# A change to a kernel

A Trainium2 kernel in raw Bass. Each change is traced through the code before it is run; then its result is given, and at the end why.

## The inputs

From the reference program:

~~~python
kernel_name = 'mk_xattn_ffn_d1_seqx_r4_7cbf67'
~~~

The reference program's inputs, by name, type and shape:

~~~text
x: float32 [32, 256, 256]
ctx_1024: float32 [32, 256, 256]
L0_xattn_Wq1: float32 [256, 512]
L0_xattn_Wk1: float32 [256, 512]
L0_xattn_Wv1: float32 [256, 512]
L0_xattn_Wq2: float32 [256, 512]
L0_xattn_Wk2: float32 [256, 512]
L0_xattn_Wv2: float32 [256, 512]
L0_xattn_alpha_attn: float32 []
L0_xattn_Wout: float32 [512, 256]
L0_xattn_bout: float32 [256]
L0_ffn_gate_w: float32 [16, 256]
L0_ffn_w1: float32 [16, 256, 128]
L0_ffn_w3: float32 [16, 256, 128]
L0_ffn_w2: float32 [16, 128, 256]
~~~

## The kernel

This version passes the check below. Parts that the changes do not touch are left out, as marked.

~~~python
from contextlib import ExitStack
import concourse.bass as bass
from concourse import mybir
F32 = mybir.dt.float32
F32R = mybir.dt.float32r
U32 = mybir.dt.uint32
I32 = mybir.dt.int32
BF16 = mybir.dt.bfloat16
ALU = mybir.AluOpType
ACT = mybir.ActivationFunctionType
AX = mybir.AxisListType
P = 128
TOP_K = 4
EPS = 1e-5
HEAD_DIM = 64
def wait_alone(eng, sem, count):
    eng.wait_ge(sem, count)
    eng.nop(nofuse=True)
def flat(ap):
    names = " ".join("abcd"[:len(ap.shape) - 1])
    return ap.rearrange(f"p {names} -> p ({names})")
def spread(ap, axis, shape):
    return ap.unsqueeze(axis).to_broadcast(shape)
def wait(eng, sem, count):
    if isinstance(count, int) and count <= 0:
        return
    eng.wait_ge(sem, count)
def xattn_moe_kernel(nc, x, ctx, Wq1, Wk1, Wv1, Wq2, Wk2, Wv2, alpha_attn, Wout, bout,
                     gate_w, w1, w3, w2, out):
    B, S, D = x.shape
    INNER = Wq1.shape[1]
    E, _, I = w1.shape
    KT = D // P
    ST = S // P
    PAIRS = INNER // P
    STEPS = 2 * PAIRS
    PROJS = 6 * INNER * KT // 512
    SCALE = HEAD_DIM ** -0.5
    TOKENS = B * S
    TT = TOKENS // P
    REGION = TOKENS + P
    ROW = D + 4
    TILES = TOKENS * TOP_K // P + E
    DUMP = TOKENS * TOP_K
    GROUPS = TILES // 2
    LOADS = 8
    TC = -(-TILES // P)
    assert S == 2 * P and D == 2 * P and INNER == 4 * P and I == P and B >= 4 and B % 4 == 0
    assert GROUPS % LOADS == 0 and GROUPS >= 3 * LOADS
    ROUTER_STEPS = 19
    x_rows = nc.dram_tensor("x_rows", [E * REGION + E * P, ROW], F32, kind="Internal").ap()
    y_rows = nc.dram_tensor("y_rows", [DUMP + 2 * E * P, D], F32, kind="Internal").ap()
    mid_rows = nc.dram_tensor("mid_rows", [TOKENS, D], F32, kind="Internal").ap()
    tile_table = nc.dram_tensor("tile_table", [2, TC * P], I32, kind="Internal").ap()
    with ExitStack() as stack:
        def sb(name, shape, dt=F32, stack=stack):
            return stack.enter_context(nc.sbuf_tensor(name, shape, dt))
        def ps(name, shape, dt=F32, stack=stack):
            return stack.enter_context(nc.psum_tensor(name, shape, dt))
        def sem(name):
            return stack.enter_context(nc.semaphore(name))
        PROJ = [Wq2, Wk2, Wv2, Wk1, Wq1, Wv1]
        wgu = [sb("wgu_hi", [P, E, KT, 2, I], F32R), sb("wgu_lo", [P, E, KT, 2, I], F32R)]
# ... lines 64 to 66 left out
        bias = sb("bias", [P, D])
# ... lines 68 to 70 left out
        before = sb("before", [P, P], BF16)
# ... lines 72 to 78 left out
        base = sb("base", [P, E])
        target = sb("target", [P, ST, TOP_K])
        table_row = sb("table_row", [1, 2, TC * P], I32)
        steps128 = sb("steps128", [P, TT])
        tri = sb("tri", [P, E, E])
        tile_no = sb("tile_no", [P, TC])
        with ExitStack() as a:
            wp = [sb("wp_hi", [P, 6, KT, INNER], F32R, a), sb("wp_lo", [P, 6, KT, INNER], F32R, a)]
            gate_rows = sb("gate_rows", [E, D], stack=a)
# ... lines 88 to 95 left out
            attnT = sb("attnT", [P, PAIRS, S], stack=a)
            moeT = [sb("moeT_hi", [P, KT, S], F32R, a), sb("moeT_lo", [P, KT, S], F32R, a)]
            routed = sb("routed", [P, ST, TOP_K, ROW], stack=a)
            pad_target = sb("pad_target", [P, 2 * E], I32, a)
            small = lambda name, shape, dt=F32: sb(name, shape, dt, a)
            mx, nmx, sums, inv, rec = ([small(f"{n}{i}", [P, 4]) for i in range(2)]
                                       for n in ("mx", "nmx", "sums", "inv", "rec"))
# ... lines 103 to 120 left out
        with ExitStack() as later:
# ... lines 122 to 129 left out
            y_out = [sb(f"y_out{i}", [P, 2, D], stack=later) for i in range(4)]
            plan = lambda name, shape, dt=F32: sb(name, shape, dt, later)
            count = plan("count", [P, E])
            over = plan("over", [P, E, TT])
            ntiles = plan("ntiles", [P, E])
            trin = plan("trin", [P, E, E])
            ends = plan("ends", [P, E])
            past = plan("past", [P, TC, E])
# ... lines 138 to 152 left out
        p_gu = ps("p_gu", [P, 2, 2, 2 * I])
        p_at = ps("p_at", [P, 2, 512])
        p_y = ps("p_y", [P, 2, 2, D])
        sems = {}
        def new(*names):
            for n in names:
                sems[n] = sem(n)
            return [sems[n] for n in names] if len(names) > 1 else sems[names[0]]
        piece_in = [sem(f"piece_in{i}") for i in range(4)]
        const_in, x_landed, ctx_landed, mid_stored, rows_sent, pads_sent = new(
            "const_in", "x_landed", "ctx_landed", "mid_stored", "rows_sent", "pads_sent")
        table_out, table_in = new("table_out", "table_in")
        xg_in = [sem(f"xg_in{i}") for i in range(LOADS)]
        y_sent = [sem(f"y_sent{i}") for i in range(4)]
        y_back = [sem(f"y_back{i}") for i in range(4)]
        out_stored = [sem(f"out_stored{i}") for i in range(4)]
        consts_set, al_set, piece_hi, piece_lo, gate_t, gate_hi, gate_lo = new(
            "consts_set", "al_set", "piece_hi", "piece_lo", "gate_t", "gate_hi", "gate_lo")
# ... lines 171 to 182 left out
        xg_t, xgT_hi, xgT_lo, gu_done, tanh_done, gate_step, act_set, act_t, actT_hi, actT_lo, down_done, y_set = new(
            "xg_t", "xgT_hi_set", "xgT_lo_set", "gu_done", "tanh_done", "gate_step", "act_set", "act_t",
            "actT_hi_set", "actT_lo_set", "down_done", "y_set")
# ... lines 186 to 202 left out
        DOWN = E // 4
# ... lines 204 to 209 left out
        EARLY = len(pieces) - DOWN
# ... lines 211 to 216 left out
        N_CONST = 4
        block = stack.enter_context(nc.Block())
        def stage_a(eng, body):
            body(0, True, False)
            body(1, True, True)
            with eng.Fori(2, B) as b:
                body(b, True, True)
            body(B, False, True)
        def stage_b(eng, body, before=0, after=3):
            for j in range(-before, LOADS):
                body(j, j % LOADS)
            with eng.Fori(1, GROUPS // LOADS - 1) as q:
                for r in range(LOADS):
                    body(LOADS * q + r, r)
            for j in range(GROUPS - LOADS, GROUPS + after):
                body(j, j % LOADS)
        def exists(j):
            return not isinstance(j, int) or 0 <= j < GROUPS
        @block.sync
        def _(sp):
            sp.dma_start(rows[:, :, :], ctx_dram[0]).then_inc(ctx_landed, 16)
            sp.dma_start(x_in[:, :, :], x_dram[0]).then_inc(x_landed, 16)
            sp.dma_start(gate_rows[:, :], gate_w).then_inc(const_in, 16)
            sp.dma_start(wout[:, :, :], Wout.rearrange("(c p) n -> p c n", p=P)).then_inc(const_in, 16)
            sp.dma_start(bias[:, :], bout.rearrange("(a n) -> a n", a=1).to_broadcast([P, D])).then_inc(const_in, 16)
            sp.dma_start(al[:, 0:1], alpha_attn.rearrange("(a n) -> a n", a=1).to_broadcast([P, 1])).then_inc(const_in, 16)
            def load_piece(n):
                for dst, src in pieces[n][0]:
                    sp.dma_start(dst, src).then_inc(piece_in[n % 4], 16)
            for n in range(EARLY):
                if n >= 4:
                    sp.wait_ge(piece_hi, n - 3)
                    sp.wait_ge(piece_lo, min(n - 3, EARLY - DOWN))
                load_piece(n)
            def pad(row, n):
                sp.dma_start(x_rows[bass.ds(row, P), 0:D], bias[:, :]).then_inc(pads_sent, 16)
                sp.dma_start(x_rows[bass.ds(row, P), D:D + 1].bitcast(I32), pad_target[:, n:n + 1],
                             allow_slow_non_contiguous=True).then_inc(pads_sent, 16)
            sp.wait_ge(const_in, 16 * N_CONST)
            sp.wait_ge(consts_set, 7)
            for e in range(E):
                pad((E * REGION) + e * P, E + e)
            def iteration(b, load, store):
                if load:
                    sp.wait_ge(x_t, b + 1)
                    sp.dma_start(rows[:, :, :], ctx_dram[b + 1]).then_inc(ctx_landed, 16)
                if store:
                    sp.wait_ge(mid_set, b)
                    sp.dma_start(mid_dram[b - 1], x_mid[:, :, :]).then_inc(mid_stored, 16)
                if load:
                    sp.wait_ge(ln1_set, b + 1)
                    sp.wait_ge(x_res_set, b + 1)
                    sp.dma_start(x_in[:, :, :], x_dram[b + 1]).then_inc(x_landed, 16)
            iteration(0, True, False)
            with sp.Fori(1, B - 1) as b:
# ... lines 272 to 274 left out
            for n in range(EARLY, EARLY + DOWN):
                load_piece(n)
            iteration(B, False, True)
            sp.wait_ge(plan_step, 13)
            for e in range(E):
                row = sp.value_load(base_i[0:1, e:e + 1], min_val=e * REGION, max_val=e * REGION + TOKENS)
                pad(row, e)
            sp.wait_ge(plan_step, 15)
            sp.dma_start(tile_table.rearrange("v (c p) -> p v c", p=P), table[:, :, :],
                         allow_slow_non_contiguous=True).then_inc(table_out, 16)
            sp.wait_ge(table_out, 16)
            sp.dma_start(table_row[:, :, :], tile_table.rearrange("(a v) n -> a v n", a=1)).then_inc(table_in, 16)
            sp.wait_ge(table_in, 16)
            sp.wait_ge(pads_sent, 16 * 4 * E)
            sp.wait_ge(rows_sent, 16 * ST * TOP_K * B)
            sp.wait_ge(mid_stored, 16 * B)
            def load_group(row_pair, r):
                for i in range(2):
                    row = sp.value_load(table_row[0:1, 0, bass.ds(row_pair + i, 1)], min_val=0, max_val=E * REGION + (E - 1) * P)
                    sp.dma_start(xg[r][:, i, 0:D + 1], x_rows[bass.ds(row, P), 0:D + 1]).then_inc(xg_in[r], 16)
            for r in range(LOADS):
                load_group(2 * r, r)
            with sp.Fori(1, GROUPS // LOADS) as q:
                for r in range(LOADS):
                    wait_alone(sp, xg_t, LOADS * (q - 1) + r + 1)
                    sp.wait_ge(y_sent[r % 4], 32 * (2 * q + r // 4 - 1))
                    load_group(2 * LOADS * q + 2 * r, r)
            for i in range(4):
                sp.wait_ge(y_sent[i], 32 * (GROUPS // 4))
            for r in range(4):
                sp.dma_start(y_in[r][:, :, :, :], y_dram[r]).then_inc(y_back[r], 16)
                sp.dma_start(z[r][:, :, :], mid_dram[r]).then_inc(y_back[r], 16)
            if B > 4:
# ... lines 308 to 313 left out
        def _(pool):
            for t in (ident, before, ones, routed):
                v = t[tuple([slice(None)] * len(t.shape))]
                pool.memset(v, 1.0 if t is ones or t is before else 0.0).then_inc(consts_set, 1)
            pool.wait_ge(consts_set, 4)
            pool.affine_select(out=ident[:, :], in_=ident[:, :], compare_op=ALU.not_equal, fill=1.0,
                               base=0, pattern=[[-1, P]], channel_multiplier=1).then_inc(consts_set, 1)
            pool.affine_select(out=before[:, :], in_=before[:, :], compare_op=ALU.is_gt, fill=0.0,
                               base=0, pattern=[[1, P]], channel_multiplier=-1).then_inc(consts_set, 1)
            pool.iota(pad_target[:, :], [[P, 2 * E]], base=DUMP, channel_multiplier=1).then_inc(consts_set, 1)
            pool.memset(mhalf[:, :], -0.5).then_inc(consts_set, 1)
            for t, pattern, start, mult in (
                    (expert[:, :], [[1, E]], 0, 0),
                    (region[:, :], [[REGION, E]], 0, 0),
                    (base[:, :], [[REGION, E]], 0, 0),
                    (target[:, :, :], [[P * TOP_K, ST], [1, TOP_K]], 0, TOP_K),
                    (steps128[:, :], [[P, TT]], 0, 0),
                    (tri[:, :, :], [[1, E], [-1, E]], 0, 0),
                    (tile_no[:, :], [[P, TC]], 0, 1)):
                pool.iota(t, pattern, base=start, channel_multiplier=mult,
                          allow_small_or_imprecise_dtypes=True).then_inc(consts_set, 1)
            pool.wait_ge(const_in, 16 * N_CONST)
            def rsqrt(n):
                pool.wait_ge(ve_set, n)
                pool.tensor_tensor(rstd[:, :], ve[:, :], mhalf[:, :], ALU.pow).then_inc(rstd_set, 1)
            def send(i):
                t, k = i // TOP_K, i % TOP_K
                pool.indirect_dma_start(x_rows, bass.IndirectOffsetOnAxis(ap=slot_i[:, t, k:k + 1], axis=0),
                                        routed[:, t, k, :], None).then_inc(rows_sent, 16)
            def normalise(b, u):
                pool.wait_ge(rec_set, STEPS * b + u + 1)
                pr, rc = probs[u % 2], rec[u % 2]
                pool.tensor_tensor(pr[:, 0, 0, :], pr[:, 0, 0, :], rc[:, 0:1].to_broadcast([P, S]),
                                   ALU.mult).then_inc(normed_p, 1)
                pool.tensor_scalar(pr[:, 0, 1, :], pr[:, 0, 1, :], rc[:, 1:2], None, ALU.mult).then_inc(normed_p, 1)
            def iteration(b, cur, prev):
                if cur:
                    rsqrt(norm1(b))
                if prev:
                    rsqrt(norm2(b, cur))
                if cur:
                    wait(pool, mid_set, b)
                    pool.wait_ge(x_landed, 16 * (b + 1))
                    pool.tensor_tensor(x_res[:, :, :], x_in[:, :, :], spread(bias[:, :], 1, [P, ST, D]),
                                       ALU.add).then_inc(x_res_set, 1)
                    for u in range(STEPS):
                        normalise(b, u)
                        if prev and u >= 2:
                            if u == 2:
                                wait_alone(pool, router_step, ROUTER_STEPS * b)
                                wait_alone(pool, copies_set, b)
                            for i in {6: (4, 5), 7: (6, 7)}.get(u, (u - 2,)):
                                send(i)
                elif prev:
                    pool.wait_ge(router_step, ROUTER_STEPS * b)
                    pool.wait_ge(copies_set, b)
                    for i in range(ST * TOP_K):
                        send(i)
# ... lines 372 to 381 left out
        def _(act):
# ... lines 383 to 410 left out
            def iteration(b, cur, prev):
                pb = b - 1
                if cur:
                    act.wait_ge(ctx_t, b + 1)
                    wait(act, proj_done, PROJS * b)
                    act.copy(flat(rowsT[0][:, :, :]), p_x[:, :]).then_inc(rowsT_hi, 1)
                if prev:
                    probsT_out(pb, STEPS - 2)
                    attn_evac(pb, PAIRS - 2)
                if cur:
                    proj_evac(b, 0, flat(qT[0][:, 0:2, :]))
                if prev:
                    probsT_out(pb, STEPS - 1)
                if cur:
                    proj_evac(b, 1, flat(qT[0][:, 2:4, :]))
                if prev:
                    attn_evac(pb, PAIRS - 1)
                if cur:
                    proj_evac(b, 2, flat(kT[1][:, 0:2, :]))
                    proj_evac(b, 3, flat(kT[1][:, 2:4, :]))
                    proj_evac(b, 4, val[1][:, 0, :])
                    proj_evac(b, 5, val[1][:, 1, :])
                    act.wait_ge(x_t, b + 1)
                    act.copy(flat(rowsT[0][:, :, :]), p_pt[:, 0, :]).then_inc(rowsT_hi, 1)
                    proj_evac(b, 6, flat(kT[0][:, 0:2, :]))
                    proj_evac(b, 7, flat(kT[0][:, 2:4, :]))
                    proj_evac(b, 8, flat(qT[1][:, 0:2, :]))
                if prev:
                    act.wait_ge(moe_t, pb + 1)
                    wait(act, logits_done, pb)
                    act.copy(flat(moeT[0][:, :, :]), p_pt[:, 1, :]).then_inc(moeT_hi, 1)
                if cur:
                    proj_evac(b, 9, flat(qT[1][:, 2:4, :]))
                    proj_evac(b, 10, val[0][:, 0, :])
                if prev:
                    act.wait_ge(logits_read, pb + 1)
                    wait(act, router_step, ROUTER_STEPS * pb)
                    act.activation(pexp[:, :, :], lexp[:, :, :], ACT.Exp).then_inc(router_exp, 1)
                if cur:
                    proj_evac(b, 11, val[0][:, 1, :])
                    for u in range(STEPS):
                        if u >= 2:
                            probsT_out(b, u - 2)
                        exps(b, u)
                        if u >= 4 and u % 2 == 0:
                            attn_evac(b, u // 2 - 2)
            stage_a(act, iteration)
            def group(j, r):
                if exists(j + 1):
                    i = (r + 1) % 2
                    act.wait_ge(xg_t, j + 2)
                    wait(act, gu_done, j)
                    act.copy(flat(xgT[i][0][:, :, :, :]), flat(p_xt[:, i, :, :, :])).then_inc(xgT_hi, 1)
                if exists(j):
                    i = r % 2
                    act.wait_ge(gu_done, j + 1)
                    wait(act, act_t, j - 1)
                    act.activation(gated[i][:, :, :], p_gu[:, i, :, 0:I], ACT.Tanh, scale=0.5).then_inc(tanh_done, 1)
                if exists(j - 1):
                    i = (r + 1) % 2
                    act.wait_ge(act_t, j)
                    wait(act, down_done, j - 2)
                    act.copy(flat(actT[i][0][:, :, :]), p_at[:, i, 0:2 * P]).then_inc(actT_hi, 1)
                if exists(j - 2):
                    i = r % 2
                    act.wait_ge(down_done, j - 1)
                    o = (r + 2) % 4
                    wait(act, y_sent[o], 8 * (j - 2 - o))
                    act.copy(flat(y_out[o][:, :, :]), flat(p_y[:, i, :, :])).then_inc(y_set, 1)
            stage_b(act, group, before=1, after=2)
            for r in range(4):
                act.wait_ge(z_step, ST * TOP_K * (r + 1))
                act.dma_start(out_dram[r], z[r][:, :, :]).then_inc(out_stored[r], 16)
# ... lines 484 to 491 left out
        def _(dve):
            dve.wait_ge(al_set, 1)
            dve.tensor_scalar(alphas[:, 0:1], al[:, 1:2], 0.5, 0.5, ALU.mult, ALU.add).then_inc(al_set, 1)
            dve.tensor_scalar(alphas[:, 1:2], al[:, 1:2], -0.5, 0.5, ALU.mult, ALU.add).then_inc(al_set, 1)
            for n in range(EARLY - DOWN):
                dve.wait_ge(piece_hi, n + 1)
                hi, lo = pieces[n][1]
                dve.tensor_tensor(lo, slot[n % 4], hi.bitcast(F32), ALU.subtract).then_inc(piece_lo, 1)
            dve.wait_ge(gate_hi, 1)
            dve.tensor_tensor(flat(wgate[1][:, :, :]), p_x[:, 0:KT * E], flat(wgate[0][:, :, :]).bitcast(F32),
                              ALU.subtract).then_inc(gate_lo, 1)
            dve.wait_ge(consts_set, 15)
            def probsT_out(b, u):
                dve.wait_ge(pt_done, 2 * (STEPS * b + u) + 2)
                wait(dve, av_done, STEPS * b + u)
                dve.tensor_copy(flat(probsT[:, 1, :, :]), p_pt[:, 1, :]).then_inc(pt_out_b, 1)
            def layer_norm(n, src, dst, done):
                for t in range(ST):
                    last = dve.bn_stats(stats[:, t, :], src[:, t, :])
# ... lines 511 to 515 left out
                dve.wait_ge(mv_set, n)
                dve.tensor_scalar(ve[:, :], mv[:, :, 1], EPS, None, ALU.add).then_inc(ve_set, 1)
                dve.wait_ge(rstd_set, n)
                for t in range(ST):
# ... lines 520 to 522 left out
            def router(m):
                step = ROUTER_STEPS * m
                TE = [P, ST, TOP_K, E]
# ... lines 526 to 552 left out
            def route(m):
                step = ROUTER_STEPS * m
                TE = [P, ST, TOP_K, E]
# ... lines 556 to 590 left out
            def iteration(b, cur, prev):
                pb = b - 1
                if cur:
                    dve.wait_ge(rowsT_hi, 2 * b + 1)
                    wait(dve, proj_done, PROJS * b)
                    dve.tensor_tensor(flat(rowsT[1][:, :, :]), p_x[:, :],
                                      flat(rowsT[0][:, :, :]).bitcast(F32), ALU.subtract).then_inc(rowsT_lo, 1)
                if prev:
                    probsT_out(pb, STEPS - 2)
                    probsT_out(pb, STEPS - 1)
                if cur:
                    dve.wait_ge(x_landed, 16 * (b + 1))
                    dve.wait_ge(ctx_t, b + 1)
                    layer_norm(norm1(b), x_in, lambda t: rows[:, t, :], ln1_set)
                    dve.wait_ge(rowsT_hi, 2 * b + 2)
                    dve.wait_ge(proj_done, PROJS * b + 6)
                    dve.tensor_tensor(flat(rowsT[1][:, :, :]), p_pt[:, 0, :],
                                      flat(rowsT[0][:, :, :]).bitcast(F32), ALU.subtract).then_inc(rowsT_lo, 1)
                if prev:
                    dve.wait_ge(outp_done, pb + 1)
                    dve.wait_ge(x_res_set, pb + 1)
                    wait(dve, mid_stored, 16 * pb)
                    dve.tensor_tensor(flat(x_mid[:, :, :]), p_av[:, :], flat(x_res[:, :, :]),
                                      ALU.add).then_inc(mid_set, 1)
                    dve.wait_ge(mid_set, pb + 1)
                    wait(dve, rows_sent, 16 * ST * TOP_K * pb)
                    layer_norm(norm2(b, cur), x_mid, lambda t: routed[:, t, 0, 0:D], ln2_set)
                    dve.wait_ge(moeT_hi, pb + 1)
                    wait(dve, logits_done, pb)
                    dve.tensor_tensor(flat(moeT[1][:, :, :]), p_pt[:, 1, :],
                                      flat(moeT[0][:, :, :]).bitcast(F32), ALU.subtract).then_inc(moeT_lo, 1)
                    router(pb)
                if prev and not cur:
                    route(pb)
                for u in range(STEPS if cur else 0):
                    row_max(b, u)
                    if u:
                        normalise(b, u - 1)
                    if u >= 2:
                        probsT_out(b, u - 2)
                    if prev and u == 1:
                        route(pb)
                    if prev and u == 0:
                        copies(pb)
                if cur:
                    normalise(b, STEPS - 1)
                else:
                    copies(pb)
# ... lines 639 to 644 left out
            n_steps = [0]
            def planned(ins):
                n_steps[0] += 1
                ins.then_inc(plan_step, 1)
                dve.wait_ge(plan_step, n_steps[0])
            TE = [P, TC, E]
            dve.wait_ge(router_step, ROUTER_STEPS * B)
            planned(dve.tensor_tensor(count[:, :], base[:, :], region[:, :], ALU.subtract))
            planned(dve.tensor_tensor(over[:, :, :], spread(count[:, :], 2, [P, E, TT]),
                                      spread(steps128[:, :], 1, [P, E, TT]), ALU.is_gt))
            planned(dve.tensor_reduce(ntiles[:, :], over[:, :, :], AX.X, ALU.add))
            planned(dve.tensor_scalar(tri[:, :, :], tri[:, :, :], 0.0, None, ALU.is_ge))
            planned(dve.tensor_tensor(trin[:, :, :], tri[:, :, :], spread(ntiles[:, :], 1, [P, E, E]), ALU.mult))
            planned(dve.tensor_reduce(ends[:, :], trin[:, :, :], AX.X, ALU.add))
            planned(dve.tensor_tensor(past[:, :, :], spread(tile_no[:, :], 2, TE), spread(ends[:, :], 1, TE), ALU.is_ge))
            planned(dve.tensor_reduce(texp[:, :], past[:, :, :], AX.X, ALU.add))
            planned(dve.tensor_tensor(pastn[:, :, :], past[:, :, :], spread(ntiles[:, :], 1, TE), ALU.mult))
            planned(dve.tensor_reduce(tstart[:, :], pastn[:, :, :], AX.X, ALU.add))
            planned(dve.tensor_tensor(tstart[:, :], tile_no[:, :], tstart[:, :], ALU.subtract))
            planned(dve.tensor_scalar(trow[:, :], texp[:, :], float(REGION), None, ALU.mult))
            planned(dve.tensor_copy(base_i[:, :], base[:, :]))
            planned(dve.scalar_tensor_tensor(trow[:, :], tstart[:, :], float(P), trow[:, :], ALU.mult, ALU.add))
            dve.tensor_scalar(table[:, 1, :], texp[:, :], float(E - 1), None, ALU.min)
            planned(dve.tensor_copy(table[:, 0, :], trow[:, :]))
            for n in range(EARLY, EARLY + DOWN):
                dve.wait_ge(piece_in[n % 4], arrived(n))
                lo, e = pieces[n][1][1], 4 * (n - EARLY)
                dve.tensor_tensor(lo, slot[n % 4], flat(wdn_hi[:, e:e + 4, :]).bitcast(F32),
                                  ALU.subtract).then_inc(piece_lo, 1)
            def group(j, r):
                if exists(j + 1):
                    i = (r + 1) % 2
                    dve.wait_ge(xgT_hi, j + 2)
                    wait(dve, gu_done, j)
                    dve.tensor_tensor(flat(xgT[i][1][:, :, :, :]), flat(p_xt[:, i, :, :, :]),
                                      flat(xgT[i][0][:, :, :, :]).bitcast(F32), ALU.subtract).then_inc(xgT_lo, 1)
                if exists(j):
                    i = r % 2
                    dve.wait_ge(tanh_done, j + 1)
                    dve.scalar_tensor_tensor(gated[i][:, :, :], gated[i][:, :, :], 1.0, p_gu[:, i, :, 0:I],
                                             ALU.add, ALU.mult).then_inc(gate_step, 1)
                    dve.wait_ge(gate_step, j + 1)
                    dve.tensor_tensor(gated[i][:, :, :], p_gu[:, i, :, I:2 * I], gated[i][:, :, :],
                                      ALU.mult).then_inc(act_set, 1)
                if exists(j - 1):
                    i = (r + 1) % 2
                    dve.wait_ge(actT_hi, j)
                    wait(dve, down_done, j - 2)
                    dve.tensor_tensor(flat(actT[i][1][:, :, :]), p_at[:, i, 0:2 * P],
                                      flat(actT[i][0][:, :, :]).bitcast(F32), ALU.subtract).then_inc(actT_lo, 1)
            stage_b(dve, group, before=1, after=1)
            def total(b, r, loads):
                dve.wait_ge(y_back[r], loads)
                for k in range(TOP_K):
                    for t in range(ST):
                        if k:
                            dve.wait_ge(z_step, ST * TOP_K * b + ST * k + t - 1)
                        dve.scalar_tensor_tensor(z[r][:, t, :], y_in[r][:, t, k, :],
                                                 share[:, bass.ds(ST * b + t, 1), k], z[r][:, t, :],
                                                 ALU.mult, ALU.add).then_inc(z_step, 1)
            for r in range(4):
                total(r, r, 32)
# ... lines 707 to 711 left out
        def _(pe):
            pe.wait_ge(consts_set, 15)
            pe.wait_ge(const_in, 16 * N_CONST)
            for k in range(KT):
                last = pe.transpose(p_x[:, k * E:(k + 1) * E], gate_rows[:, k * P:(k + 1) * P], ident[0:E, 0:E])
            last.then_inc(gate_t, 1)
            PASSES = ((0, 0), (0, 1), (1, 0))
# ... lines 719 to 821 left out
            def iteration(b, cur, prev):
                pb = b - 1
                if cur:
                    pe.wait_ge(ctx_landed, 16 * (b + 1))
                    wait(pe, router_step, ROUTER_STEPS * (b - 1))
                    if isinstance(b, int) and b == 0:
                        pe.wait_ge(gate_lo, 1)
                    transpose_rows(p_x, lambda t: rows[:, t, :]).then_inc(ctx_t, 1)
                if prev:
                    probs_t(pb, STEPS - 2)
                    attend(pb, STEPS - 3)
                if cur:
                    pe.wait_ge(rowsT_lo, 2 * b + 1)
                    if isinstance(b, int) and b == 0:
                        pe.wait_ge(piece_lo, 6)
                    project(b, 0)
                if prev:
                    attend(pb, STEPS - 2)
                    probs_t(pb, STEPS - 1)
                if cur:
                    project(b, 1)
                if prev:
                    attend(pb, STEPS - 1)
                if cur:
                    for n in range(2, 6):
                        project(b, n)
                    pe.wait_ge(ln1_set, b + 1)
                    wait(pe, pt_out_a, STEPS * b)
                    transpose_rows(p_pt[:, 0, :], lambda t: rows[:, t, :]).then_inc(x_t, 1)
                if prev:
                    out_project(pb)
                if cur:
                    pe.wait_ge(rowsT_lo, 2 * b + 2)
                    for n in range(6, 9):
                        project(b, n)
                if prev:
                    pe.wait_ge(ln2_set, pb + 1)
                    pe.wait_ge(pt_out_b, STEPS * b)
                    transpose_rows(p_pt[:, 1, :], lambda t: routed[:, t, 0, 0:D]).then_inc(moe_t, 1)
                if cur:
                    project(b, 9)
                    project(b, 10)
                if prev:
                    logits(pb)
                if cur:
                    project(b, 11)
                    for u in range(STEPS):
                        scores(b, u)
                        if prev and u == 1:
                            places(pb)
                        if u >= 3:
                            attend(b, u - 3)
                        if u >= 2:
                            probs_t(b, u - 2)
                else:
                    places(pb)
            stage_a(pe, iteration)
            pe.wait_ge(table_in, 16)
            pe.wait_ge(piece_lo, EARLY)
            def expert_of(j, i):
                return pe.value_load(table_row[0:1, 1, bass.ds(2 * j + i, 1)], min_val=0, max_val=E - 1)
            def group(j, r):
                if exists(j + 1):
                    i = (r + 1) % 2
                    pe.wait_ge(xg_in[(r + 1) % LOADS], xg_loads(j + 1, r + 1))
                    wait(pe, xgT_lo, j)
                    for n in range(2):
                        for k in range(KT):
                            mm = pe.transpose(p_xt[:, i, n, k, :], xg[(r + 1) % LOADS][:, n, k * P:(k + 1) * P], ident[:, :])
                    mm.then_inc(xg_t, 1)
                if exists(j):
                    i = r % 2
                    e = [expert_of(j, n) for n in range(2)]
                    pe.wait_ge(xgT_lo, j + 1)
                    wait(pe, act_set, j - 1)
                    for n in range(2):
                        m = 0
                        for k in range(KT):
                            for h, a in PASSES:
                                mm = pe.matmul(p_gu[:, i, n, :], xgT[i][h][:, n, k, :],
                                               wgu[a][:, bass.ds(e[n], 1), k, :, :].rearrange("p e g i -> p (e g i)"),
                                               start=(m == 0), stop=(m == 5))
                                m += 1
                    mm.then_inc(gu_done, 1)
                if exists(j - 1):
                    i = (r + 1) % 2
                    pe.wait_ge(act_set, j)
                    wait(pe, actT_lo, j - 2)
                    for n in range(2):
                        mm = pe.transpose(p_at[:, i, n * P:(n + 1) * P], gated[i][:, n, :], ident[:, :])
                    mm.then_inc(act_t, 1)
                if exists(j - 2):
                    i = r % 2
                    e = [expert_of(j - 2, n) for n in range(2)]
                    pe.wait_ge(actT_lo, j - 1)
                    wait(pe, y_set, j - 4)
                    for n in range(2):
                        for m, (h, a) in enumerate(PASSES):
                            mm = pe.matmul(p_y[:, i, n, :], actT[i][h][:, n, :],
                                           wdn[a][:, bass.ds(e[n], 1), :].rearrange("p e d -> p (e d)"),
                                           start=(m == 0), stop=(m == 2))
                    mm.then_inc(down_done, 1)
            def xg_loads(j, r):
                return 32 // LOADS * (j - r % LOADS) + 32
            stage_b(pe, group, before=1, after=2)
_INS = ['x', 'ctx_1024', 'L0_xattn_Wq1', 'L0_xattn_Wk1', 'L0_xattn_Wv1', 'L0_xattn_Wq2', 'L0_xattn_Wk2',
        'L0_xattn_Wv2', 'L0_xattn_alpha_attn', 'L0_xattn_Wout', 'L0_xattn_bout', 'L0_ffn_gate_w', 'L0_ffn_w1',
        'L0_ffn_w3', 'L0_ffn_w2']
def kernel(**inputs):
# ... lines 931 to 936 left out
    for name in _INS:
        a = _np.ascontiguousarray(inputs[name])
        arrays[f"in_{name}_dram"] = a
        args.append(nc.dram_tensor(f"in_{name}_dram", a.shape, _mybir.dt.from_np(a.dtype), kind="ExternalInput").ap())
    shape = _np.shape(inputs["x"])
    args.append(nc.dram_tensor("out_0_dram", shape, _mybir.dt.float32, kind="ExternalOutput").ap())
# ... lines 943 to 946 left out
~~~

## The check

Each version is built for the chip and then run in the instruction-level simulator with its race detector on. The run must end, and the outputs must be finite and agree with the reference within bounds. A version can fail by a data race, a semaphore race, a deadlock, NaN or inf, wrong values, a read of memory that it has not written, or a refusal by the build. The simulator fills memory that was never written with NaN and refuses most reads of bytes that still belong to an earlier tile.

## Change 1, to the kernel above

~~~diff
--- before.py
+++ after.py
@@ -38,18 +38,19 @@
     SCALE = HEAD_DIM ** -0.5
     TOKENS = B * S
     TT = TOKENS // P
-    REGION = TOKENS + P
+    GROUP = 2 * P
+    REGION = TOKENS + GROUP
     ROW = D + 4
-    TILES = TOKENS * TOP_K // P + E
+    GROUPS = TOKENS * TOP_K // GROUP + E
+    MOST = TOKENS // GROUP
     DUMP = TOKENS * TOP_K
-    GROUPS = TILES // 2
     LOADS = 8
-    TC = -(-TILES // P)
+    TC = -(-GROUPS // P)
     assert S == 2 * P and D == 2 * P and INNER == 4 * P and I == P and B >= 4 and B % 4 == 0
     assert GROUPS % LOADS == 0 and GROUPS >= 3 * LOADS
     ROUTER_STEPS = 19
-    x_rows = nc.dram_tensor("x_rows", [E * REGION + E * P, ROW], F32, kind="Internal").ap()
-    y_rows = nc.dram_tensor("y_rows", [DUMP + 2 * E * P, D], F32, kind="Internal").ap()
+    x_rows = nc.dram_tensor("x_rows", [E * REGION + E * GROUP, ROW], F32, kind="Internal").ap()
+    y_rows = nc.dram_tensor("y_rows", [DUMP + 2 * E * GROUP, D], F32, kind="Internal").ap()
     mid_rows = nc.dram_tensor("mid_rows", [TOKENS, D], F32, kind="Internal").ap()
     tile_table = nc.dram_tensor("tile_table", [2, TC * P], I32, kind="Internal").ap()
     with ExitStack() as stack:
@@ -79,9 +80,9 @@
         base = sb("base", [P, E])
         target = sb("target", [P, ST, TOP_K])
         table_row = sb("table_row", [1, 2, TC * P], I32)
-        steps128 = sb("steps128", [P, TT])
+        fills = sb("fills", [P, MOST])
         tri = sb("tri", [P, E, E])
-        tile_no = sb("tile_no", [P, TC])
+        group_no = sb("group_no", [P, TC])
         with ExitStack() as a:
             wp = [sb("wp_hi", [P, 6, KT, INNER], F32R, a), sb("wp_lo", [P, 6, KT, INNER], F32R, a)]
             gate_rows = sb("gate_rows", [E, D], stack=a)
@@ -96,7 +97,7 @@
             attnT = sb("attnT", [P, PAIRS, S], stack=a)
             moeT = [sb("moeT_hi", [P, KT, S], F32R, a), sb("moeT_lo", [P, KT, S], F32R, a)]
             routed = sb("routed", [P, ST, TOP_K, ROW], stack=a)
-            pad_target = sb("pad_target", [P, 2 * E], I32, a)
+            pad_target = sb("pad_target", [P, 2 * E, 2], I32, a)
             small = lambda name, shape, dt=F32: sb(name, shape, dt, a)
             mx, nmx, sums, inv, rec = ([small(f"{n}{i}", [P, 4]) for i in range(2)]
                                        for n in ("mx", "nmx", "sums", "inv", "rec"))
@@ -130,8 +131,8 @@
             y_out = [sb(f"y_out{i}", [P, 2, D], stack=later) for i in range(4)]
             plan = lambda name, shape, dt=F32: sb(name, shape, dt, later)
             count = plan("count", [P, E])
-            over = plan("over", [P, E, TT])
-            ntiles = plan("ntiles", [P, E])
+            over = plan("over", [P, E, MOST])
+            ngroups = plan("ngroups", [P, E])
             trin = plan("trin", [P, E, E])
             ends = plan("ends", [P, E])
             past = plan("past", [P, TC, E])
@@ -159,8 +160,8 @@
                 sems[n] = sem(n)
             return [sems[n] for n in names] if len(names) > 1 else sems[names[0]]
         piece_in = [sem(f"piece_in{i}") for i in range(4)]
-        const_in, x_landed, ctx_landed, mid_stored, rows_sent, pads_sent = new(
-            "const_in", "x_landed", "ctx_landed", "mid_stored", "rows_sent", "pads_sent")
+        const_in, x_landed, ctx_landed, mid_stored, rows_sent, pads_sent, first_pads = new(
+            "const_in", "x_landed", "ctx_landed", "mid_stored", "rows_sent", "pads_sent", "first_pads")
         table_out, table_in = new("table_out", "table_in")
         xg_in = [sem(f"xg_in{i}") for i in range(LOADS)]
         y_sent = [sem(f"y_sent{i}") for i in range(4)]
@@ -248,14 +249,14 @@
                     sp.wait_ge(piece_hi, n - 3)
                     sp.wait_ge(piece_lo, min(n - 3, EARLY - DOWN))
                 load_piece(n)
-            def pad(row, n):
-                sp.dma_start(x_rows[bass.ds(row, P), 0:D], bias[:, :]).then_inc(pads_sent, 16)
-                sp.dma_start(x_rows[bass.ds(row, P), D:D + 1].bitcast(I32), pad_target[:, n:n + 1],
-                             allow_slow_non_contiguous=True).then_inc(pads_sent, 16)
+            def pad(row, n, groups, done):
+                to = x_rows[bass.ds(row, groups * GROUP), :].rearrange("(n p) d -> p n d", p=P)
+                sp.dma_start(to[:, :, 0:D], spread(bias[:, :], 1, [P, 2 * groups, D])).then_inc(done, 16)
+                sp.dma_start(to[:, :, D:D + 1].bitcast(I32), flat(pad_target[:, n:n + groups, :]).unsqueeze(2),
+                             allow_slow_non_contiguous=True).then_inc(done, 16)
             sp.wait_ge(const_in, 16 * N_CONST)
             sp.wait_ge(consts_set, 7)
-            for e in range(E):
-                pad((E * REGION) + e * P, E + e)
+            pad(E * REGION, E, E, pads_sent)
             def iteration(b, load, store):
                 if load:
                     sp.wait_ge(x_t, b + 1)
@@ -275,32 +276,39 @@
             for n in range(EARLY, EARLY + DOWN):
                 load_piece(n)
             iteration(B, False, True)
+            def pad_expert(e, done):
+                pad(sp.value_load(base_i[0:1, e:e + 1], min_val=e * REGION, max_val=e * REGION + TOKENS), e, 1, done)
+            EAGER = 4
             sp.wait_ge(plan_step, 13)
-            for e in range(E):
-                row = sp.value_load(base_i[0:1, e:e + 1], min_val=e * REGION, max_val=e * REGION + TOKENS)
-                pad(row, e)
+            for e in range(EAGER):
+                pad_expert(e, first_pads)
             sp.wait_ge(plan_step, 15)
             sp.dma_start(tile_table.rearrange("v (c p) -> p v c", p=P), table[:, :, :],
                          allow_slow_non_contiguous=True).then_inc(table_out, 16)
             sp.wait_ge(table_out, 16)
             sp.dma_start(table_row[:, :, :], tile_table.rearrange("(a v) n -> a v n", a=1)).then_inc(table_in, 16)
+            sp.wait_ge(rows_sent, 16 * ST * TOP_K * B)
+            sp.wait_ge(first_pads, 32 * EAGER)
             sp.wait_ge(table_in, 16)
-            sp.wait_ge(pads_sent, 16 * 4 * E)
-            sp.wait_ge(rows_sent, 16 * ST * TOP_K * B)
-            sp.wait_ge(mid_stored, 16 * B)
-            def load_group(row_pair, r):
-                for i in range(2):
-                    row = sp.value_load(table_row[0:1, 0, bass.ds(row_pair + i, 1)], min_val=0, max_val=E * REGION + (E - 1) * P)
-                    sp.dma_start(xg[r][:, i, 0:D + 1], x_rows[bass.ds(row, P), 0:D + 1]).then_inc(xg_in[r], 16)
-            for r in range(LOADS):
-                load_group(2 * r, r)
+            def load_group(j, r):
+                row = sp.value_load(table_row[0:1, 0, bass.ds(j, 1)], min_val=0, max_val=E * REGION + (E - 1) * GROUP)
+                sp.dma_start(xg[r][:, :, 0:D + 1],
+                             x_rows[bass.ds(row, GROUP), 0:D + 1].rearrange("(n p) d -> p n d", p=P)).then_inc(xg_in[r], 16)
+            for r in range(EAGER):
+                load_group(r, r)
+            for e in range(EAGER, E):
+                pad_expert(e, pads_sent)
+            sp.wait_ge(pads_sent, 32 * (E - EAGER + 1))
+            for r in range(EAGER, LOADS):
+                load_group(r, r)
             with sp.Fori(1, GROUPS // LOADS) as q:
                 for r in range(LOADS):
                     wait_alone(sp, xg_t, LOADS * (q - 1) + r + 1)
                     sp.wait_ge(y_sent[r % 4], 32 * (2 * q + r // 4 - 1))
-                    load_group(2 * LOADS * q + 2 * r, r)
+                    load_group(LOADS * q + r, r)
             for i in range(4):
                 sp.wait_ge(y_sent[i], 32 * (GROUPS // 4))
+            sp.wait_ge(mid_stored, 16 * B)
             for r in range(4):
                 sp.dma_start(y_in[r][:, :, :, :], y_dram[r]).then_inc(y_back[r], 16)
                 sp.dma_start(z[r][:, :, :], mid_dram[r]).then_inc(y_back[r], 16)
@@ -320,16 +328,16 @@
                                base=0, pattern=[[-1, P]], channel_multiplier=1).then_inc(consts_set, 1)
             pool.affine_select(out=before[:, :], in_=before[:, :], compare_op=ALU.is_gt, fill=0.0,
                                base=0, pattern=[[1, P]], channel_multiplier=-1).then_inc(consts_set, 1)
-            pool.iota(pad_target[:, :], [[P, 2 * E]], base=DUMP, channel_multiplier=1).then_inc(consts_set, 1)
+            pool.iota(pad_target[:, :, :], [[GROUP, 2 * E], [P, 2]], base=DUMP, channel_multiplier=1).then_inc(consts_set, 1)
             pool.memset(mhalf[:, :], -0.5).then_inc(consts_set, 1)
             for t, pattern, start, mult in (
                     (expert[:, :], [[1, E]], 0, 0),
                     (region[:, :], [[REGION, E]], 0, 0),
                     (base[:, :], [[REGION, E]], 0, 0),
                     (target[:, :, :], [[P * TOP_K, ST], [1, TOP_K]], 0, TOP_K),
-                    (steps128[:, :], [[P, TT]], 0, 0),
+                    (fills[:, :], [[GROUP, MOST]], 0, 0),
                     (tri[:, :, :], [[1, E], [-1, E]], 0, 0),
-                    (tile_no[:, :], [[P, TC]], 0, 1)):
+                    (group_no[:, :], [[P, TC]], 0, 1)):
                 pool.iota(t, pattern, base=start, channel_multiplier=mult,
                           allow_small_or_imprecise_dtypes=True).then_inc(consts_set, 1)
             pool.wait_ge(const_in, 16 * N_CONST)
@@ -456,28 +464,27 @@
                             attn_evac(b, u // 2 - 2)
             stage_a(act, iteration)
             def group(j, r):
+                if exists(j - 1):
+                    i = (r + 1) % 2
+                    act.wait_ge(gu_done, j)
+                    wait(act, act_t, j - 2)
+                    act.activation(gated[i][:, :, :], p_gu[:, i, :, 0:I], ACT.Tanh, scale=0.5).then_inc(tanh_done, 1)
+                if exists(j - 2):
+                    i = r % 2
+                    act.wait_ge(act_t, j - 1)
+                    wait(act, down_done, j - 3)
+                    act.copy(flat(actT[i][0][:, :, :]), p_at[:, i, 0:2 * P]).then_inc(actT_hi, 1)
+                if exists(j - 3):
+                    i, o = (r + 1) % 2, (r + 1) % 4
+                    act.wait_ge(down_done, j - 2)
+                    wait(act, y_sent[o], 8 * (j - 3 - o))
+                    act.copy(flat(y_out[o][:, :, :]), flat(p_y[:, i, :, :])).then_inc(y_set, 1)
                 if exists(j + 1):
                     i = (r + 1) % 2
                     act.wait_ge(xg_t, j + 2)
                     wait(act, gu_done, j)
                     act.copy(flat(xgT[i][0][:, :, :, :]), flat(p_xt[:, i, :, :, :])).then_inc(xgT_hi, 1)
-                if exists(j):
-                    i = r % 2
-                    act.wait_ge(gu_done, j + 1)
-                    wait(act, act_t, j - 1)
-                    act.activation(gated[i][:, :, :], p_gu[:, i, :, 0:I], ACT.Tanh, scale=0.5).then_inc(tanh_done, 1)
-                if exists(j - 1):
-                    i = (r + 1) % 2
-                    act.wait_ge(act_t, j)
-                    wait(act, down_done, j - 2)
-                    act.copy(flat(actT[i][0][:, :, :]), p_at[:, i, 0:2 * P]).then_inc(actT_hi, 1)
-                if exists(j - 2):
-                    i = r % 2
-                    act.wait_ge(down_done, j - 1)
-                    o = (r + 2) % 4
-                    wait(act, y_sent[o], 8 * (j - 2 - o))
-                    act.copy(flat(y_out[o][:, :, :]), flat(p_y[:, i, :, :])).then_inc(y_set, 1)
-            stage_b(act, group, before=1, after=2)
+            stage_b(act, group, before=1, after=3)
             for r in range(4):
                 act.wait_ge(z_step, ST * TOP_K * (r + 1))
                 act.dma_start(out_dram[r], z[r][:, :, :]).then_inc(out_stored[r], 16)
@@ -650,17 +657,17 @@
             TE = [P, TC, E]
             dve.wait_ge(router_step, ROUTER_STEPS * B)
             planned(dve.tensor_tensor(count[:, :], base[:, :], region[:, :], ALU.subtract))
-            planned(dve.tensor_tensor(over[:, :, :], spread(count[:, :], 2, [P, E, TT]),
-                                      spread(steps128[:, :], 1, [P, E, TT]), ALU.is_gt))
-            planned(dve.tensor_reduce(ntiles[:, :], over[:, :, :], AX.X, ALU.add))
+            planned(dve.tensor_tensor(over[:, :, :], spread(count[:, :], 2, [P, E, MOST]),
+                                      spread(fills[:, :], 1, [P, E, MOST]), ALU.is_gt))
+            planned(dve.tensor_reduce(ngroups[:, :], over[:, :, :], AX.X, ALU.add))
             planned(dve.tensor_scalar(tri[:, :, :], tri[:, :, :], 0.0, None, ALU.is_ge))
-            planned(dve.tensor_tensor(trin[:, :, :], tri[:, :, :], spread(ntiles[:, :], 1, [P, E, E]), ALU.mult))
+            planned(dve.tensor_tensor(trin[:, :, :], tri[:, :, :], spread(ngroups[:, :], 1, [P, E, E]), ALU.mult))
             planned(dve.tensor_reduce(ends[:, :], trin[:, :, :], AX.X, ALU.add))
-            planned(dve.tensor_tensor(past[:, :, :], spread(tile_no[:, :], 2, TE), spread(ends[:, :], 1, TE), ALU.is_ge))
+            planned(dve.tensor_tensor(past[:, :, :], spread(group_no[:, :], 2, TE), spread(ends[:, :], 1, TE), ALU.is_ge))
             planned(dve.tensor_reduce(texp[:, :], past[:, :, :], AX.X, ALU.add))
-            planned(dve.tensor_tensor(pastn[:, :, :], past[:, :, :], spread(ntiles[:, :], 1, TE), ALU.mult))
+            planned(dve.tensor_tensor(pastn[:, :, :], past[:, :, :], spread(ngroups[:, :], 1, TE), ALU.mult))
             planned(dve.tensor_reduce(tstart[:, :], pastn[:, :, :], AX.X, ALU.add))
-            planned(dve.tensor_tensor(tstart[:, :], tile_no[:, :], tstart[:, :], ALU.subtract))
+            planned(dve.tensor_tensor(tstart[:, :], group_no[:, :], tstart[:, :], ALU.subtract))
             planned(dve.tensor_scalar(trow[:, :], texp[:, :], float(REGION), None, ALU.mult))
             planned(dve.tensor_copy(base_i[:, :], base[:, :]))
             planned(dve.scalar_tensor_tensor(trow[:, :], tstart[:, :], float(P), trow[:, :], ALU.mult, ALU.add))
@@ -672,27 +679,27 @@
                 dve.tensor_tensor(lo, slot[n % 4], flat(wdn_hi[:, e:e + 4, :]).bitcast(F32),
                                   ALU.subtract).then_inc(piece_lo, 1)
             def group(j, r):
+                if exists(j - 1):
+                    i = (r + 1) % 2
+                    dve.wait_ge(tanh_done, j)
+                    dve.scalar_tensor_tensor(gated[i][:, :, :], gated[i][:, :, :], 1.0, p_gu[:, i, :, 0:I],
+                                             ALU.add, ALU.mult).then_inc(gate_step, 1)
+                    dve.wait_ge(gate_step, j)
+                    dve.tensor_tensor(gated[i][:, :, :], p_gu[:, i, :, I:2 * I], gated[i][:, :, :],
+                                      ALU.mult).then_inc(act_set, 1)
+                if exists(j - 2):
+                    i = r % 2
+                    dve.wait_ge(actT_hi, j - 1)
+                    wait(dve, down_done, j - 3)
+                    dve.tensor_tensor(flat(actT[i][1][:, :, :]), p_at[:, i, 0:2 * P],
+                                      flat(actT[i][0][:, :, :]).bitcast(F32), ALU.subtract).then_inc(actT_lo, 1)
                 if exists(j + 1):
                     i = (r + 1) % 2
                     dve.wait_ge(xgT_hi, j + 2)
                     wait(dve, gu_done, j)
                     dve.tensor_tensor(flat(xgT[i][1][:, :, :, :]), flat(p_xt[:, i, :, :, :]),
                                       flat(xgT[i][0][:, :, :, :]).bitcast(F32), ALU.subtract).then_inc(xgT_lo, 1)
-                if exists(j):
-                    i = r % 2
-                    dve.wait_ge(tanh_done, j + 1)
-                    dve.scalar_tensor_tensor(gated[i][:, :, :], gated[i][:, :, :], 1.0, p_gu[:, i, :, 0:I],
-                                             ALU.add, ALU.mult).then_inc(gate_step, 1)
-                    dve.wait_ge(gate_step, j + 1)
-                    dve.tensor_tensor(gated[i][:, :, :], p_gu[:, i, :, I:2 * I], gated[i][:, :, :],
-                                      ALU.mult).then_inc(act_set, 1)
-                if exists(j - 1):
-                    i = (r + 1) % 2
-                    dve.wait_ge(actT_hi, j)
-                    wait(dve, down_done, j - 2)
-                    dve.tensor_tensor(flat(actT[i][1][:, :, :]), p_at[:, i, 0:2 * P],
-                                      flat(actT[i][0][:, :, :]).bitcast(F32), ALU.subtract).then_inc(actT_lo, 1)
-            stage_b(dve, group, before=1, after=1)
+            stage_b(dve, group, before=1, after=2)
             def total(b, r, loads):
                 dve.wait_ge(y_back[r], loads)
                 for k in range(TOP_K):
@@ -878,9 +885,12 @@
             stage_a(pe, iteration)
             pe.wait_ge(table_in, 16)
             pe.wait_ge(piece_lo, EARLY)
-            def expert_of(j, i):
-                return pe.value_load(table_row[0:1, 1, bass.ds(2 * j + i, 1)], min_val=0, max_val=E - 1)
+            def expert_of(j):
+                return pe.value_load(table_row[0:1, 1, bass.ds(j, 1)], min_val=0, max_val=E - 1)
+            experts = {}
             def group(j, r):
+                if exists(j - 2) and r < 2:
+                    experts[(r - 2) % LOADS] = expert_of(j - 2)
                 if exists(j + 1):
                     i = (r + 1) % 2
                     pe.wait_ge(xg_in[(r + 1) % LOADS], xg_loads(j + 1, r + 1))
@@ -891,7 +901,7 @@
                     mm.then_inc(xg_t, 1)
                 if exists(j):
                     i = r % 2
-                    e = [expert_of(j, n) for n in range(2)]
+                    experts[r] = expert_of(j)
                     pe.wait_ge(xgT_lo, j + 1)
                     wait(pe, act_set, j - 1)
                     for n in range(2):
@@ -899,7 +909,7 @@
                         for k in range(KT):
                             for h, a in PASSES:
                                 mm = pe.matmul(p_gu[:, i, n, :], xgT[i][h][:, n, k, :],
-                                               wgu[a][:, bass.ds(e[n], 1), k, :, :].rearrange("p e g i -> p (e g i)"),
+                                               wgu[a][:, bass.ds(experts[r], 1), k, :, :].rearrange("p e g i -> p (e g i)"),
                                                start=(m == 0), stop=(m == 5))
                                 m += 1
                     mm.then_inc(gu_done, 1)
@@ -912,17 +922,16 @@
                     mm.then_inc(act_t, 1)
                 if exists(j - 2):
                     i = r % 2
-                    e = [expert_of(j - 2, n) for n in range(2)]
                     pe.wait_ge(actT_lo, j - 1)
-                    wait(pe, y_set, j - 4)
+                    wait(pe, y_set, j - 3)
                     for n in range(2):
                         for m, (h, a) in enumerate(PASSES):
                             mm = pe.matmul(p_y[:, i, n, :], actT[i][h][:, n, :],
-                                           wdn[a][:, bass.ds(e[n], 1), :].rearrange("p e d -> p (e d)"),
+                                           wdn[a][:, bass.ds(experts[(r - 2) % LOADS], 1), :].rearrange("p e d -> p (e d)"),
                                            start=(m == 0), stop=(m == 2))
                     mm.then_inc(down_done, 1)
             def xg_loads(j, r):
-                return 32 // LOADS * (j - r % LOADS) + 32
+                return 16 // LOADS * (j - r % LOADS) + 16
             stage_b(pe, group, before=1, after=2)
 _INS = ['x', 'ctx_1024', 'L0_xattn_Wq1', 'L0_xattn_Wk1', 'L0_xattn_Wv1', 'L0_xattn_Wq2', 'L0_xattn_Wk2',
         'L0_xattn_Wv2', 'L0_xattn_alpha_attn', 'L0_xattn_Wout', 'L0_xattn_bout', 'L0_ffn_gate_w', 'L0_ffn_w1',
~~~

### Trace

1. The hunks in order.
 - Constants: `GROUP = 2 * P`, `REGION = TOKENS + GROUP`, a new `GROUPS` and `MOST`; `x_rows` and `y_rows` are resized.
 - `steps128`, `tile_no` and `ntiles` become `fills`, `group_no` and `ngroups`; `over` is sized by `MOST`; `pad_target` becomes [P, 2E, 2].
 - New semaphore `first_pads`.
 - SP: `pad` writes whole 256-row groups; four eager pads and loads; one 256-row load per group; the `mid_stored` wait moves later.
 - Pool iotas follow the new names.
 - ACT and DVE group bodies are reordered, one trip deeper.
 - DVE plan is renamed, with one entry per group.
 - PE: one expert per group, kept in `experts`; `y_set` wait becomes j-3; `xg_loads` uses 16 per load.

2. Sizes. Old asserts need (8B + E)/2 to be a multiple of 8 with B a multiple of 4, so E is a multiple of 16. New `GROUPS` is 4B + E, for example 32 at B=4, E=16, or 80 at B=16, and both satisfy the asserts. The number of groups is bounded by TOKENS*4/256 plus one partial per expert, so the table is long enough.

3. Do ACT, DVE and PE still interlock? PE body j transposes xg j+1, runs gate/up of j, transposes act j-1 and runs down of j-2. ACT body j does tanh j-1 (`gu_done` j, from PE body j-1), actT j-2 (`act_t` j-1, PE body j-1), y_out j-3 (`down_done` j-2, PE body j-1), then xgT j+1 (`xg_t` j+2, first in PE body j). PE gate/up j needs `xgT_lo` j+1, set in DVE body j-1. PE's transpose of j-1 needs `act_set` j, set in DVE body j from ACT body j. PE's down j-2 needs `actT_lo` j-1, from DVE body j. Every wait points to an earlier or already reached item, so no cycle appears.

4. Buffer reuse. `gated[i]` for j-1 was last used by j-3, and `act_t >= j-2` covers it. `actT[i]` for j-2 was last used by j-4, and `down_done >= j-3` covers it. `p_y[i]` for j-2 was used by j-4, and `y_set >= j-3` covers group j-4. `p_xt[i]` for j+1 needs group j-1 drained, which `xgT_lo >= j` gives. These close.

5. Trip counts. y_out at j-3 for the last group needs j up to GROUPS+2, which `after=3` reaches. DVE's j-2 needs GROUPS+1, given by `after=2`. The o index for j-3 is (r+1)%4, equal to (j-3)%4 since LOADS is 8. Correct.

6. Loads. One DMA gives 16 per group on `xg_in[j % 8]`. `xg_loads(j, r)` is 2*(j - r%8) + 16: j=0 gives 16, j=8 gives 32, j=16 gives 48. Correct. PE's `experts[r]` is written in body r; for r < 2 the value carried across a loop edge is reloaded by `expert_of(j - 2)`. No stale register.

7. Pads. `first_pads` reaches 32*4. `pads_sent` gets 32 from the tail pad and 12*32 from the rest (E=16), which is `32 * (E - EAGER + 1)`, 416. Groups 0 to 3 can only belong to experts 0 to 3 if each of those has a row, and their pads and `rows_sent` are waited for. The later pads still read `pad_target`, from scope `a`, after four loads into `xg` of scope `later`. Do the addresses meet? The declarations in between are left out, so nothing is claimed from it.

8. Plan values. `fills` is 0, 256, 512, ... so `ngroups` is ceil(count/256). `ends` is the running sum of groups, `texp` the expert of group g, and `tstart` becomes g minus the groups of earlier experts, an index counted in groups of 256.

9. Does the row follow that unit? `trow` starts as `texp * float(REGION)`, and then the unchanged line runs: `scalar_tensor_tensor(trow[:, :], tstart[:, :], float(P), trow[:, :], ALU.mult, ALU.add)`. The step is P = 128, not 256. SP loads `x_rows[bass.ds(row, GROUP), 0:D + 1]`, 256 rows from that start. For expert e, index 0 loads rows 0..255, index 1 loads 128..383, index 2 loads 256..511. With n groups, rows 0..128n+127 are covered, while the expert holds up to 256n.

10. With real numbers: count 1000 gives n = 4, covering rows 0..639; rows 640..999 are never loaded. Count 500 gives n = 2, covering 0..383; 116 rows are lost. Counts of 257 to 384 lose nothing. The average per expert is 4*TOKENS/16 = 64B, so 256 at B=4, 512 at B=8, 1024 at B=16. The code's `if B > 4` and dynamic loops allow the larger batches.

11. What becomes of the lost rows? Each routed row's own target is column D, a unique row below DUMP in `y_rows`. The lost rows are never scattered, so those `y_rows` stay unwritten. SP afterwards loads all of `y_dram[r]` into `y_in`, and `total` multiplies and adds every k slot into z, which goes to `out_dram`. The view and `return_group` are not printed, but no printed line initialises `y_rows`. Unwritten DRAM is NaN in the simulator.

12. A second effect: neighbouring groups of an expert both carry rows such as 128..255, so two scatters name the same `y_rows` targets. Tail groups overlap likewise on dump rows. The Trainium skill (DMA: Bandwidth & Descriptors) says that two DMAs through one engine are not ordered, so those writes could count as a race unless the unseen `return_group` waits between them. Both carry the same values, so values alone would not differ.

13. Weighing: the synchronisation seen closes, while the stride of 128 against groups of 256 contradicts the row plan. The forecast is failure, most likely by NaN from `y_rows` rows that no group ever wrote. Next come a reported race between the duplicate scatters and a direct report of the unwritten read. A pass remains possible only if all counts stay at 384 or below and the duplicates go unflagged.

Verdict before the run: it produces NaN or inf (chance of passing: 7 in 100).

### Result

The version failed with a data race.

~~~text
RaceCondition: Single-core race (core 0)
WRITE(y_rows) without proper synchronization with prior op WRITE(y_rows) that updates y_sent0 to 32, but this WRITE only waited on y_sent0 >= 0. Both are SDMA packets (numbered per (queue, engine) ring, over the whole run, in the order their producers registered them): prior is packet #257 on SWDGE queue 0 (qPoolDynamic) engine 0; current is packet #258 on SWDGE queue 0 (qPoolDynamic) engine 0: same ring (engine 0), but no packet from #257 up to (not including) #258 carries DMB or WB, and a bit on the later packet itself orders nothing before it. Remedy: DMB or WB on the earlier packet (or one [cut]
Prior Instruction I-1127 :  PL DMACopy out=[dt.float32@y_rows_set:[[256, 40960], [1, 256]]] in=[dt.float32@y_out0_set+256:[[512, 128], [1, 256]], dt.int32@xg0_set+516:[[520, 128], [1, 1]], R[Pool_last_index_1125]] queue=qPoolDynamic mode=Copy oob_is_err=True cce_op=AluOpType.bypass single_packet=False ant_dge_precooked=False  update:S[y_sent0]+=16
Current Instruction I-1132 :  PL DMACopy out=[dt.float32@y_rows_set:[[256, 40960], [1, 256]]] in=[dt.float32@y_out1_set:[[512, 128], [1, 256]], dt.int32@xg1_set+256:[[520, 128], [1, 1]], R[Pool_last_index_1130]] queue=qPoolDynamic mode=Copy oob_is_err=True cce_op=AluOpType.bypass single_packet=False ant_dge_precooked=False  update:S[y_sent1]+=16
~~~

## Trying a fix

Step 12's duplicate scatters, from step 9's `float(P)`: `y_out0` offset 256 with `xg0` offset 516 is group 0's second half; `y_out1` with `xg1` offset 256 is group 1's first. Both name expert rows 128..255. The row start must step by `GROUP`.

~~~diff
--- before.py
+++ after.py
@@ -671,5 +671,5 @@
             planned(dve.tensor_scalar(trow[:, :], texp[:, :], float(REGION), None, ALU.mult))
             planned(dve.tensor_copy(base_i[:, :], base[:, :]))
-            planned(dve.scalar_tensor_tensor(trow[:, :], tstart[:, :], float(P), trow[:, :], ALU.mult, ALU.add))
+            planned(dve.scalar_tensor_tensor(trow[:, :], tstart[:, :], float(GROUP), trow[:, :], ALU.mult, ALU.add))
             dve.tensor_scalar(table[:, 1, :], texp[:, :], float(E - 1), None, ALU.min)
             planned(dve.tensor_copy(table[:, 0, :], trow[:, :]))
~~~

Consecutive groups now load disjoint blocks of 256 rows, so every routed row and every dump row is scattered once. At most E groups are unused, so the tail index stays within `(E - 1) * GROUP`, the bound in `load_group`. No wait or allocation changes. The remaining risk is that later pads read `pad_target` after loads into `xg`, whose addresses rest on left-out lines; a pass is likely. Chance of passing: 90 in 100.

The patched version passed the check.

The run confirms the row step as the fault, and it reports no harm from the later pads; the patched version was not run on a chip. It cures the fault and gives up none of the change. The forecast's "every dump row is scattered once" is false: an expert's pad rows past its last group are not loaded, so each dump row is scattered at most once.

## Why change 1 failed

The deciding rule is that a later write is not ordered after an earlier write even within one ring, and nothing is ordered across engines. The DMA page of the Trainium skill gives a kernel author one ordering, the first DMA's completion semaphore. Unordered scatters therefore need disjoint targets.

In the original kernel, tiles of 128 rows matched the step of `P`, so no row was loaded twice.

On a chip. The harm would be there too (not run): the duplicate writes should carry equal values, but an expert's n groups cover only 128n + 128 rows, and the `y_rows` entries of the rows beyond are not written by any printed line.

The trace in hindsight. Steps 8 to 12 reached the cause, including the duplicate scatters. Step 13 ranked wrongly, placing NaN "most likely" above the race. The overlapping scatters occur at groups 0 and 1, while the unwritten rows are read only after SP has waited for every `y_sent`. Step 12 made the race hang on an unseen wait in `return_group`. The printed code pointed against one: four `y_sent` semaphores, with ACT waiting only for the reuse of its own `y_out[o]`, and distinct dump rows for every pad, which fits scatters left unordered.

Step 10 left B open. The message's 40960 rows give 1024B + 512E, and at E=32 `wgu`, the two halves of `wdn`, `xg` and `y_out`, all used in the expert loop, would need 128 + 64 + 16.25 + 8 KiB by the shapes in which they are declared or used, beyond the 208 KiB usable. With E a multiple of 16 (step 2), that leaves E=16 and B=32. The mean is then 2048 rows per expert, so loss is certain.

Step 7's condition is too strict: groups 0 to 3 belong to experts 0 to 3 whenever those four experts have at least four groups between them, even if one of them has no row. The patched version keeps that dependence, and its pass does not settle inputs that break it.

To carry over. When a change enlarges the block that one table entry stands for, check every factor that turns an entry index into a row. If blocks then overlap and no wait orders their scatters, rank the duplicate scatter ahead of the later read of rows never written.
